# A change to a kernel

A Trainium2 kernel in raw Bass. Each change is traced through the code before it is run; then its result is given, and at the end why.

## The inputs

The reference program's inputs, by name, type and shape:

~~~text
x: float32 [8, 1024, 512]
cond_1024: float32 [8, 512]
L0_cond_base_layer: float32 [512, 512]
L0_cond_w1: float32 [512, 512]
L0_cond_b1: float32 [512]
L0_cond_w2: float32 [512, 8192]
L0_cond_b2: float32 [8192]
L0_cond_ln_g: float32 [512]
L0_cond_ln_b: float32 [512]
L1_cond_weight: float32 [512, 512]
~~~

## The kernel

This version passes the check below. Parts that the changes do not touch are left out, as marked.

~~~python
from contextlib import ExitStack
import concourse.bass as bass
from concourse import mybir
ALU = mybir.AluOpType
ACT = mybir.ActivationFunctionType
F32 = mybir.dt.float32
F32R = mybir.dt.float32r
P = 128
B = 8
T = 1024
D = 512
RANK = 8
KC = D // P
HALVES = 2
TH = T // HALVES
UNITS = 16
STORED = 5
BANKS = 4
RTMP = 2
LN_EPS = 1e-5
D_EPS = 1e-8
YS_SCALE = float(D) ** -0.5
STREAMS = 7
PAIRS = 4
RAW = 6
X_RING = 4
Q_RING = 8
FAST = (1, 3, 4, 5, 6, 7)
STEPS = (("a11", "b11", 0, True), ("a12", "b21", 2, True), ("s2", "t2", 0, False), ("s3", "t3", 2, True),
         ("s1", "t1", 0, False), ("s4", "b22", 0, False), ("a22", "t4", 2, False))
X_QUARTER = {"b11": (0, 0), "b21": (0, 1), "b12": (1, 0), "b22": (1, 1)}
X_LAST = {(0, 0): "t1", (0, 1): "t4", (1, 0): "t3", (1, 1): "b22", "sum": "t2"}
X_HOME = {"b11": (0, 0), "b21": (0, 1), "b22": (1, 1), "t1": (0, 0), "t3": (1, 0), "t4": (0, 1), "t2": "sum"}
X_LOADS = (((1, 0), (0, 0), (0, 1), (1, 1)), ((0, 0), (0, 1), (1, 0), (1, 1)))
Q_HOME = {"a11": (0, 0), "a12": (0, 1), "a22": (1, 1), "s2": (0, 0), "s3": (1, 0), "s4": (0, 1), "s1": "sum"}
ORDER = (1, 3, 0, 5, 6, 7)
NO = {b: i for i, b in enumerate(ORDER)}
FIRST = 3
PAIR = (2, 4)
PAIR_SLOT = {"b11": 0, "b21": 1, "t2": 2, "t3": 3, "t1": 4, "b22": 0, "t4": 1}
PAIR_T = ("b11", "b21", "t2", "t1", "t3", "b22", "t4")
PAIR_S = ("s1", "s3", "s2", "s4")
LATE_AT = {(3, 4): (5, 0), (3, 5): (5, 1), (3, 6): (5, 2), (4, 0): (5, 3), (4, 4): (6, 0), (4, 5): (6, 1),
           (4, 6): (6, 2), (5, 0): (6, 3), (5, 5): (7, 0), (5, 6): (7, 1), (6, 0): (7, 2), (6, 1): (7, 3)}
W2_AFTER = {(1, 2): 7, ("pair", 1): 5, ("pair", 4): 4}
W2_HOME = (0, 1, 2, 3, 4, 5, 6, 0, 1, 2, 3, 4, 0, 1, 2, 3)
def cond_residual_kernel(nc, xT, condp, w0T, w0n, w1n, wm, w2u, b2q, out):
    ctx = ExitStack()
    with ctx:
        def sb(name, shape, dt=F32):
            return ctx.enter_context(nc.sbuf_tensor(name, shape, dt))
        def sem(name):
            return ctx.enter_context(nc.semaphore(name))
        base = sb("base", [P, STORED, KC, D])
        w0s = sb("w0s", [P, 2, KC, D], F32R)
        qs = sb("qs", [P, Q_RING, 2, D], F32R)
# ... lines 57 to 84 left out
        d_row = nc.dram_tensor("d_row", (P, KC), F32).ap()
# ... lines 86 to 94 left out
        def pair_t(x):
            at = PAIR_SLOT[x]
            return xs[:, at] if at < X_RING else qs[:, 6:8]
        def w0_quarter(i, j):
            return w0raw[:, 2 * j:2 * j + 2, 2 * P * i:2 * P * i + 2 * P]
        s_raw = {"s1": s1_raw, "s3": w0_quarter(1, 0), "s2": w0_quarter(0, 0), "s4": w0_quarter(0, 1)}
        def w1_part(i, j, k):
            return w1s[:, 2 * i + k, 2 * P * j:2 * P * j + 2 * P]
        def pair_block(o, j):
            return base[:, PAIR[0] - 1:PAIR[1]:PAIR[1] - PAIR[0], o, 2 * P * j:2 * P * j + 2 * P]
# ... lines 105 to 108 left out
        tiles = [ctx.enter_context(nc.psum_tensor(f"tile{i}", [P, D], F32)) for i in range(BANKS)]
        acc2 = ctx.enter_context(nc.psum_tensor("acc2", [P, D], F32))
        spare = ctx.enter_context(nc.psum_tensor("spare", [P, D], F32))
        aux = [ctx.enter_context(nc.psum_tensor(f"aux{i}", [P, D], F32)) for i in range(2)]
# ... lines 113 to 179 left out
        t3_added = sem("t3_added")
# ... lines 181 to 195 left out
        EARLY = FIRST * KC
# ... lines 197 to 241 left out
        def x_raw(b, home):
            return raw[raw_at[b, home]]
        def raw_loaded(engine, b, home):
            engine.wait_ge(x_loaded[raw_at[b, home]], 16 * raw_loads[b, home])
        def x_slot(b, x):
            return xs[:, x_op[b, x] % X_RING]
        def q_slot(b, q):
            return qs[:, q_op[b, q] % Q_RING]
        def q_raw(b, home):
            if home == "sum":
                return q_sum[:]
            i, j = home
            return base[:, (b - 1) % STORED, 2 * j:2 * j + 2, 2 * P * i:2 * P * i + 2 * P]
        def late_fast(b):
            return KC * len([f for f in FAST if STORED <= f <= b])
        def keep(b, cc):
            return (b - 1) * KC + cc + 1
        def rs_free(engine, b, kc):
            if b == 0:
                return
            if b > FIRST:
                engine.wait_ge(r_used, 3 * b)
            elif kc < KC - 1:
                engine.wait_ge(r_used, 3 * (b - 1) + kc + 1)
            else:
                engine.wait_ge(tile_done, b * KC)
        block = ctx.enter_context(nc.Block())
        @block.sync
        def _(sp):
            def load_w2(unit):
                at = W2_HOME[unit]
                if at in W2_HOME[:unit]:
                    sp.wait_ge(acc2_steps, max(u for u in range(unit) if W2_HOME[u] == at) + 1)
                elif at == 5:
                    sp.wait_ge(h_turned, 1)
                elif at == 6:
                    sp.wait_ge(h_done, 1)
                sp.dma_start(streams[at], w2u[unit]).then_inc(w2_loaded[at], 16)
            def load_x(b, h, cp):
                at = raw_at[b, (h, cp)]
                if raw_after[b, (h, cp)]:
                    sp.wait_ge(x_lo, raw_after[b, (h, cp)])
                else:
                    sp.wait_ge(acc2_steps, UNITS)
                sp.dma_start(raw[at], xT[b, h, cp]).then_inc(x_loaded[at], 16)
# ... lines 287 to 298 left out
            sp.dma_start(b2s, b2q).then_inc(b2_loaded, 16)
            sp.wait_ge(t_lo, len(PAIR_T))
            sp.dma_start(w0nat, w0n).then_inc(w0n_loaded, 16)
            def store_block(b, name, slot):
                h, oh = int(name[2]) - 1, int(name[1]) - 1
                sp.wait_ge(block_out, dve_no[b, name, 1])
                sp.dma_start(out[b, h, oh], pairs[:, slot]).then_inc(stored[slot], 16)
# ... lines 306 to 330 left out
        def _(pool):
# ... lines 332 to 343 left out
            for c in range(2):
                for g in range(2):
                    for q in range(2):
                        src = ident[:, q * 64:(q + 1) * 64].rearrange("p (r b) -> p r b", b=B)[:, :, 4 * g:4 * g + 4]
                        dst = perm[:, 2 * c + g].rearrange("p (u v r b) -> p u v r b", u=2, v=2, b=4)
                        for i in range(2):
                            at = dst[:, q, i] if c else dst[:, i, q]
                            nc.gpsimd.tensor_copy(at, src).then_inc(perm_ready, 1)
            def add_t3(b):
                raw_loaded(pool, b, (1, 0))
                nc.gpsimd.dma_start(x_raw(b, (1, 0)), xT[b, 1, 1], accum_op=ALU.add).then_inc(t3_added, 16)
            def add_t1(b):
                pool.wait_ge(x_lo, x_op[b, "b11"] + 1)
                pool.wait_ge(x_stepped, 2 * FAST.index(b) + 1)
                nc.gpsimd.dma_start(x_raw(b, (0, 0)), xT[b, 1, 0], accum_op=ALU.add).then_inc(t1_added, 16)
            def masked(b):
                if b < 4:
                    pool.wait_ge(squared, 1)
                else:
                    pool.wait_ge(squared, 2)
                if b == 2:
                    pool.wait_ge(tile_done, EARLY)
                elif b > 2:
                    pool.wait_ge(ac_done, keep(b - 2, KC - 1))
                nc.gpsimd.tensor_scalar(amk[:, b % 2], asq[:, b // 4].bitcast(F32), mask[:, 0, b % 4:b % 4 + 1], None,
                                        ALU.mult).then_inc(amk_ready, 1)
            pool.wait_ge(mask_ready, 1)
            masked(0)
            masked(1)
            masked(2)
            add_t3(1)
            masked(3)
            add_t1(1)
            masked(4)
            add_t3(3)
            masked(5)
            add_t1(3)
            masked(6)
            add_t3(4)
            add_t1(4)
            add_t3(5)
            masked(7)
            add_t1(5)
            add_t3(6)
            add_t1(6)
            add_t3(7)
            add_t1(7)
        @block.scalar
        def _(act):
            nc.scalar.dma_start(w0raw[:, 0], w0T[:, 0]).then_inc(w0_loaded[0], 16)
            act.wait_ge(pool_step, 1)
            nc.scalar.activation(lns[:, 15, 0:1], ones[:, 0:1], ACT.Sqrt)
            def w0_high(kc):
                act.wait_ge(w0_eyed, kc + 1)
                nc.scalar.copy(w0s[:, 0, kc], w0raw[:, kc]).then_inc(w0_hi, 1)
            def r_high(b, kc):
                act.wait_ge(r_eyed, b * KC + kc + 1)
                rs_free(act, b, kc)
                nc.scalar.copy(rs[:, kc, 0], rtmp[:, kc % RTMP]).then_inc(r_hi, 1)
            def evacuate_base(b, chunks=range(KC)):
                for cc in chunks:
                    act.wait_ge(tile_done, b * KC + cc + 1)
                    nc.scalar.copy(base[:, ORDER[b] - 1, cc, :], tiles[cc][:]).then_inc(bank_free, 1)
            def w1_square(kc):
                act.wait_ge(w1_loaded[kc], 16)
                nc.scalar.activation(w1sq[:, kc], w1s[:, kc], ACT.Square).then_inc(w1sq_ready, 1)
            w0_high(0)
            r_high(0, 0)
            w1_square(0)
            act.wait_ge(ln_step, 5)
            nc.scalar.activation(lns[:, 12, 0:B], lns[:, 2, 0:B], ACT.Sqrt).then_inc(ln_root, 1)
            w1_square(1)
            w0_high(1)
            r_high(0, 1)
            w1_square(2)
            w1_square(3)
            w0_high(2)
            r_high(0, 2)
            w0_high(3)
            r_high(0, 3)
            act.wait_ge(d2_done, 1)
            nc.scalar.copy(d2_rows, aux[1][:, 0:P]).then_inc(d2_copied, 1)
# ... lines 426 to 431 left out
            nc.scalar.dma_start(d_row, dinv[:, ORDER[0]]).then_inc(d_gathered, 16)
            r_high(1, 0)
            r_high(1, 1)
            evacuate_base(0, (0, 1))
            act.wait_ge(z_ready, 1)
# ... lines 437 to 444 left out
            def pair_scale(x, i, j):
                for k in range(2):
                    for g, batch in enumerate(PAIR):
                        nc.scalar.activation(pair_raw[x][:, k, 2 * P * g:2 * P * g + 2 * P], w1_part(i, j, k), ACT.Copy,
                                             scale=ys[:, batch, 2 * i + k:2 * i + k + 1]).then_inc(t_scaled, 1)
            def t_high(x):
                nc.scalar.copy(pair_t(x)[:, 0], pair_raw[x]).then_inc(t_hi, 1)
            def pair_evacuate(name, j, oh, h):
                for m in range(2):
                    act.wait_ge(pair_done, 2 * j + m + 1)
                    nc.scalar.copy(pair_block(2 * oh + m, h),
                                   tiles[m][:].rearrange("p (g n) -> p g n", g=2)).then_inc(pair_copied, 1)
# ... lines 457 to 486 left out
            pair_evacuate("c", 4, 1, 1)
            def x_high(b, x):
                home = X_HOME[x] if b in FAST else x
                if b in FAST and x in ("t2", "t4"):
                    act.wait_ge(x_stepped, 2 * FAST.index(b) + (1 if x == "t2" else 2))
                elif b in FAST and x[0] == "t":
                    act.wait_ge(t3_added if x == "t3" else t1_added, 16 * (FAST.index(b) + 1))
                else:
                    raw_loaded(act, b, home)
                if x_op[b, x] >= X_RING:
                    act.wait_ge(tile_done, x_used[x_op[b, x] - X_RING])
                nc.scalar.copy(x_slot(b, x)[:, 0], x_raw(b, home)).then_inc(x_hi, 1)
            def squared_rows(to, g, bank, n):
                act.wait_ge(perm_done, n)
                nc.scalar.copy(to[:, g], bank[:]).then_inc(squared, 1)
            def q_high(b, q):
                if b == 0:
                    act.wait_ge(tile_done, EARLY - KC + q + 1)
                    src = tiles[q][:]
                elif b in FAST:
                    if Q_HOME[q] == "sum" or q[0] == "s":
                        act.wait_ge(q_stepped, 4 * FAST.index(b) + {"s1": 1, "s3": 2, "s2": 3, "s4": 4}[q])
                    elif b < STORED:
                        act.wait_ge(p_summed, keep(b, KC - 1))
                    else:
                        act.wait_ge(late_kept, late_fast(b) - (2 if q == "a11" else 0))
                    src = q_raw(b, Q_HOME[q])
                else:
                    act.wait_ge(p_summed, keep(b, q))
                    src = base[:, b - 1, q, :]
                if q_op[b, q] >= Q_RING:
                    act.wait_ge(tile_done, q_used[q_op[b, q] - Q_RING])
                to = q_slot(b, q)[:, 0]
                if b in FAST:
                    to = to.rearrange("p (k n) -> p k n", k=2)
                nc.scalar.copy(to, src).then_inc(p_hi, 1)
            def r_scaled_ahead(b, kc):
                act.wait_ge(r_lo, NO[b] * KC + kc + 1 - RTMP)
                nc.scalar.activation(rtmp[:, kc % RTMP], w1s[:, kc], ACT.Copy,
                                     scale=ys[:, b, kc:kc + 1]).then_inc(r_scaled, 1)
# ... lines 527 to 531 left out
            pair_evacuate("c12", 5, 0, 1)
            r_scaled_ahead(STORED, 0)
            r_scaled_ahead(STORED, 1)
            act.wait_ge(c_done, 1)
            nc.scalar.copy(c_part, aux[1][64:128, :]).then_inc(c_halved, 1)
# ... lines 537 to 541 left out
            squared_rows(csq, 1, aux[0], 4)
            x_high(0, (0, 0))
            x_high(0, (0, 1))
            for cc in range(KC):
                q_high(0, cc)
            def evacuate_out(b, h, o):
                slot = 2 * h + o // 2
                act.wait_ge(tile_done, tile_no[b, h, o])
                if o % 2 == 0 and b > 0:
                    act.wait_ge(stored[slot], 16 * b)
                nc.scalar.activation(pairs[:, slot, o % 2], tiles[o][:], ACT.Copy,
                                     scale=dts[:, b, o:o + 1]).then_inc(bank_free, 1)
                alone = (b, slot) == (B - 1, PAIRS - 1)
                if o % 2 == 1 or alone:
                    part = slice(o % 2, o % 2 + 1) if alone else slice(0, 2)
                    act.wait_ge(bank_free, act_no[b, h, o])
                    nc.scalar.dma_start(out[b, h, o // 2, :, part], pairs[:, slot, part]).then_inc(stored[slot], 16)
            def evacuate_block(b, name, j, slot, oh):
                for m in range(2):
                    act.wait_ge(tile_done, tile_no[b, j, m])
                    if m == 0:
                        act.wait_ge(stored[slot], 16 * b)
                    o = 2 * oh + m
                    by = dts_neg if name in ("c", "c12") else dts
                    nc.scalar.activation(pairs[:, slot, m], tiles[m][:], ACT.Copy,
                                         scale=by[:, b, o:o + 1]).then_inc(bank_free, 1)
            def keep_late(b, j):
                if (b, j) in LATE_AT:
                    n, cc = LATE_AT[b, j]
                    act.wait_ge(ac_done, keep(n, cc))
                    nc.scalar.copy(base[:, (n - 1) % STORED, cc], ranks[cc][:]).then_inc(late_kept, 1)
            def plain_batch(b):
                n = b + 1
                x_high(b, (1, 0))
                if b > 0:
                    r_high(NO[STORED], 0)
                    r_high(NO[STORED], 1)
                evacuate_out(b, 0, 0)
                x_high(b, (1, 1))
                if b > 0:
                    r_scaled_ahead(STORED, 2)
                    r_scaled_ahead(STORED, 3)
                evacuate_out(b, 0, 1)
                if b > 0:
                    r_high(NO[STORED], 2)
                    r_high(NO[STORED], 3)
                evacuate_out(b, 0, 2)
                evacuate_out(b, 0, 3)
                q_high(n, "a11")
                q_high(n, "a12")
                x_high(n, "b11")
                evacuate_out(b, 1, 0)
                x_high(n, "b21")
                evacuate_out(b, 1, 1)
                q_high(n, "s2")
                q_high(n, "s3")
                evacuate_out(b, 1, 2)
                evacuate_out(b, 1, 3)
            def store_last_quarter(b):
                act.wait_ge(bank_free, act_no[b, "c12", 1])
                nc.scalar.dma_start(out[b, 1, 0], pairs[:, 3]).then_inc(stored[3], 16)
            def fast_batch(b):
                n = b + 1
                late = n + 1 if STORED <= n < B - 1 else None
                keep_late(b - 1, 6)
                if b - 1 not in FAST:
                    x_high(b, "t2")
                    q_high(b, "s1")
                evacuate_block(b, "a", 0, 0, 0)
                x_high(b, "t3")
                q_high(b, "s4")
                q_high(b, "a22")
                keep_late(b, 0)
                if late:
                    r_high(NO[late], 0)
                    r_high(NO[late], 1)
                x_high(b, "t1")
                keep_late(b, 1)
                if late:
                    r_scaled_ahead(late, 2)
                    r_scaled_ahead(late, 3)
                if b == B - 2:
                    q_high(n, "a11")
                    q_high(n, "a12")
                x_high(b, "b22")
                evacuate_block(b, "b", 2, 1, 1)
                if late:
                    r_high(NO[late], 2)
                    r_high(NO[late], 3)
                x_high(b, "t4")
                if n not in FAST:
                    if n < B:
                        q_high(n, 0)
                        q_high(n, 1)
                    evacuate_block(b, "c", 4, 2, 1)
                    if n < B:
                        x_high(n, (0, 0))
                        q_high(n, 2)
                        q_high(n, 3)
                        x_high(n, (0, 1))
                    evacuate_block(b, "c12", 5, 3, 0)
                    store_last_quarter(b)
                    return
                if b < B - 2:
                    q_high(n, "a11")
                x_high(n, "b11")
                evacuate_block(b, "c", 4, 2, 1)
                x_high(n, "b21")
                keep_late(b, 4)
                if b < B - 2:
                    q_high(n, "a12")
                evacuate_block(b, "c12", 5, 3, 0)
                store_last_quarter(b)
                x_high(n, "t2")
                q_high(n, "s2")
                q_high(n, "s3")
                q_high(n, "s1")
                keep_late(b, 5)
                if STORED < n + 2 < B:
                    r_scaled_ahead(n + 2, 0)
                    r_scaled_ahead(n + 2, 1)
            for b in range(B):
                if b in FAST:
                    fast_batch(b)
                else:
                    plain_batch(b)
        @block.vector
        def _(dve):
            small = [0]
            def step(instruction):
                small[0] += 1
                instruction.then_inc(ln_step, 1)
                dve.wait_ge(ln_step, small[0])
            turn = [0]
            def d_next(instruction):
                turn[0] += 1
                instruction.then_inc(d_step, 1)
                dve.wait_ge(d_step, turn[0])
            def row(i, n=KC * B):
                return lns[:, i, 0:n]
            def by_chunk(i):
                return lns[:, i].rearrange("p (k b) -> p k b", k=KC)
            def turned(i):
                return aux[0][:, i * P:(i + 1) * P].rearrange("p (k c) -> p k c", k=KC)[:, :, 0:B]
            def over_chunks(i):
                return lns[:, i, 0:B].rearrange("p (k b) -> p k b", k=1).to_broadcast([P, KC, B])
            def over_partitions(i):
                return row(i, B).rearrange("p (b o) -> p b o", o=1)
            dve.wait_ge(cond_loaded, 16)
            step(nc.vector.tensor_reduce(over_partitions(14), cond.rearrange("p k b -> p b k"),
                                         mybir.AxisListType.X, ALU.add))
            nc.vector.tensor_scalar(ys[:].rearrange("p b k -> p k b"), cond, YS_SCALE, None,
                                    ALU.mult).then_inc(ys_ready, 1)
            dve.wait_ge(ys_ready, 1)
# ... lines 696 to 698 left out
            dve.wait_ge(sum_done, 1)
            step(nc.vector.tensor_scalar(row(0, B), aux[0][:, 0:B], 1.0 / D, None, ALU.mult))
            step(nc.vector.tensor_tensor(by_chunk(1), cond, over_chunks(0), ALU.subtract))
            nc.vector.tensor_tensor(row(5), row(1), row(1), ALU.mult).then_inc(ln_step, 1)
# ... lines 703 to 706 left out
            def add_two(kc):
                dve.wait_ge(w0_loaded[kc], 16)
                blk = w0raw[:, kc, kc * P:(kc + 1) * P]
                nc.vector.scalar_tensor_tensor(blk, ident[:], 2.0, blk, ALU.mult, ALU.add).then_inc(w0_eyed, 1)
            def w0_low(kc):
                dve.wait_ge(w0_hi, kc + 1)
                nc.vector.tensor_tensor(w0s[:, 1, kc], w0raw[:, kc], w0s[:, 0, kc].bitcast(F32),
                                        ALU.subtract).then_inc(w0_lo, 1)
            def r_scale(b, kc):
                n = b * KC + kc
                slot = rtmp[:, kc % RTMP]
                if n >= RTMP:
                    dve.wait_ge(r_lo, n + 1 - RTMP)
                scaled = nc.vector.tensor_scalar(slot, w1s[:, kc], ys[:, ORDER[b], kc:kc + 1], None, ALU.mult)
                if b == 0:
                    scaled.then_inc(r_eyed, 1)
                    return
                scaled.then_inc(r_scaled, 1)
                r_eye(b, kc)
            def r_eye(b, kc):
                n = b * KC + kc
                slot = rtmp[:, kc % RTMP]
                dve.wait_ge(r_scaled, n - KC + 1)
                blk = slot[:, kc * P:(kc + 1) * P]
                nc.vector.scalar_tensor_tensor(blk, ident[:], dinv[:, ORDER[b], kc:kc + 1], blk, ALU.mult,
                                               ALU.add).then_inc(r_eyed, 1)
            def r_low(b, kc):
                dve.wait_ge(r_hi, b * KC + kc + 1)
                nc.vector.tensor_tensor(rs[:, kc, 1], rtmp[:, kc % RTMP], rs[:, kc, 0].bitcast(F32),
                                        ALU.subtract).then_inc(r_lo, 1)
            def r_build(b):
                r_scale(b, 0)
                r_scale(b, 1)
                r_low(b, 0)
                r_scale(b, 2)
                r_low(b, 1)
                r_scale(b, 3)
                r_low(b, 2)
                r_low(b, 3)
# ... lines 746 to 805 left out
            nc.vector.tensor_reduce(mask[:, 0], sel3.rearrange("p q b -> p b q"), mybir.AxisListType.X,
                                    ALU.add).then_inc(mask_ready, 1)
            nc.vector.tensor_scalar(dts_neg[:], dts[:], -1.0, None, ALU.mult).then_inc(dts_turned, 1)
            dve.wait_ge(dts_turned, 1)
            def t_low(x):
                dve.wait_ge(t_hi, PAIR_T.index(x) + 1)
                nc.vector.tensor_tensor(pair_t(x)[:, 1], pair_raw[x], pair_t(x)[:, 0].bitcast(F32),
                                        ALU.subtract).then_inc(t_lo, 1)
            def pair_eyes(x, i):
                for k in range(2):
                    for g, batch in enumerate(PAIR):
                        blk = pair_raw[x][:, k, 2 * P * g + P * k:2 * P * g + P * k + P]
                        nc.vector.scalar_tensor_tensor(blk, ident[:], dinv[:, batch, 2 * i + k:2 * i + k + 1], blk,
                                                       ALU.mult, ALU.add).then_inc(t_eyed, 1)
            def pair_less(x, i, j, what):
                for k in range(2):
                    for g, batch in enumerate(PAIR):
                        cols = slice(2 * P * g, 2 * P * g + 2 * P)
                        nc.vector.scalar_tensor_tensor(pair_raw[x][:, k, cols], w1_part(i, j, k),
                                                       ys[:, batch, 2 * i + k:2 * i + k + 1], pair_raw[what][:, k, cols],
                                                       ALU.mult, ALU.subtract).then_inc(t_stepped, 1)
            def pair_add(name, j, copied, oh, h):
                for m in range(2):
                    dve.wait_ge(pair_done, 2 * j + m + 1)
                    dve.wait_ge(pair_copied, copied + m + 1)
                    to = pair_block(2 * oh + m, h)
                    nc.vector.tensor_tensor(to, tiles[2 + m][:].rearrange("p (g n) -> p g n", g=2), to,
                                            ALU.add).then_inc(pair_added, 1)
# ... lines 834 to 866 left out
            t_low("t4")
            dve.wait_ge(t_lo, len(PAIR_T))
            r_build(2)
            pair_add("c22", 3, 4, 1, 1)
            def fix_first(cc):
                dve.wait_ge(w0n_loaded, 16)
                blk = w0nat[:, cc, cc * P:(cc + 1) * P]
                nc.vector.scalar_tensor_tensor(blk, ident[:], 2.0, blk, ALU.mult, ALU.add).then_inc(first_fixed, 1)
                dve.wait_ge(first_fixed, 3 * cc + 1)
                dve.wait_ge(d_spread, 16)
                blk = w0nat[:, cc].rearrange("p (k q) -> p k q", k=KC)
                nc.vector.tensor_tensor(blk, d_rows_all.rearrange("p (q k) -> p k q", k=KC), blk,
                                        ALU.mult).then_inc(first_fixed, 1)
                dve.wait_ge(first_fixed, 3 * cc + 2)
                dve.wait_ge(bank_free, cc + 1)
                nc.vector.tensor_tensor(base[:, 0, cc], base[:, 0, cc], w0nat[:, cc], ALU.add).then_inc(first_fixed, 1)
            def x_low(b, x):
                home = X_HOME[x] if b in FAST else x
                dve.wait_ge(x_hi, x_op[b, x] + 1)
                nc.vector.tensor_tensor(x_slot(b, x)[:, 1], x_raw(b, home), x_slot(b, x)[:, 0].bitcast(F32),
                                        ALU.subtract).then_inc(x_lo, 1)
            def x_sums(b):
                x_sums_first(b)
                x_sums_last(b)
            def x_sums_first(b):
                if raw_after[b, "sum"]:
                    dve.wait_ge(x_lo, raw_after[b, "sum"])
                raw_loaded(dve, b, (0, 0))
                dve.wait_ge(t3_added, 16 * (FAST.index(b) + 1))
                nc.vector.tensor_tensor(x_raw(b, "sum"), x_raw(b, (1, 0)), x_raw(b, (0, 0)),
                                        ALU.add).then_inc(x_stepped, 1)
            def x_sums_last(b):
                dve.wait_ge(x_stepped, 2 * FAST.index(b) + 1)
                dve.wait_ge(x_lo, x_op[b, "b21"] + 1)
                nc.vector.tensor_tensor(x_raw(b, (0, 1)), x_raw(b, (0, 1)), x_raw(b, "sum"),
                                        ALU.add).then_inc(x_stepped, 1)
            def q_sums_first(b):
                if b < STORED:
                    dve.wait_ge(p_summed, keep(b, KC - 1))
                a11, a21, a22 = [q_raw(b, k) for k in ((0, 0), (1, 0), (1, 1))]
                nc.vector.tensor_tensor(q_raw(b, "sum"), a22, a21, ALU.subtract).then_inc(q_stepped, 1)
                nc.vector.tensor_tensor(a21, a11, a21, ALU.subtract).then_inc(q_stepped, 1)
            def q_sums_last(b):
                n = 4 * FAST.index(b)
                a11, a12 = q_raw(b, (0, 0)), q_raw(b, (0, 1))
                dve.wait_ge(q_stepped, n + 1)
                nc.vector.scalar_tensor_tensor(a11, q_raw(b, "sum"), -1.0, a11, ALU.mult,
                                               ALU.subtract).then_inc(q_stepped, 1)
                dve.wait_ge(q_stepped, n + 3)
                nc.vector.scalar_tensor_tensor(a12, a12, -1.0, a11, ALU.mult,
                                               ALU.subtract).then_inc(q_stepped, 1)
            def columns(to, by):
                return nc.vector.tensor_tensor(to[:].rearrange("p k (r b) -> p k r b", b=B),
                                               aux[0][:, 0:KC * 64].rearrange("p (k r b) -> p k r b", k=KC, b=B),
                                               by[:].rearrange("p b (k o) -> p k o b", o=1)
                                               .to_broadcast([P, KC, RANK, B]), ALU.mult)
# ... lines 923 to 931 left out
            columns(dib, dinv).then_inc(cols_ready, 1)
            fix_first(0)
            dve.wait_ge(c_halved, 1)
            nc.vector.tensor_tensor(ct, aux[1][0:64, :], c_part, ALU.add).then_inc(c_step, 1)
            dve.wait_ge(c_hi, 1)
            nc.vector.tensor_tensor(csp[64:128, :], ct, csp[0:64, :].bitcast(F32), ALU.subtract).then_inc(c_lo, 1)
            fix_first(1)
            x_low(0, (0, 0))
            x_low(0, (0, 1))
            def p_sum(b, cc):
                if b == ORDER[0]:
                    dve.wait_ge(first_fixed, 3 * cc + 3)
                dve.wait_ge(ac_done, keep(b, cc))
                if b in PAIR:
                    dve.wait_ge(pair_copied, 8)
                    dve.wait_ge(pair_added, 6)
                else:
                    dve.wait_ge(bank_free, NO[b] * KC + cc + 1)
                nc.vector.tensor_tensor(base[:, b - 1, cc, :], ranks[cc][:], base[:, b - 1, cc, :],
                                        ALU.add).then_inc(p_summed, 1)
            def q_low(b, q):
                dve.wait_ge(p_hi, q_op[b, q] + 1)
                to, hi = q_slot(b, q)[:, 1], q_slot(b, q)[:, 0].bitcast(F32)
                if b in FAST:
                    src = q_raw(b, Q_HOME[q])
                    to, hi = [a.rearrange("p (k n) -> p k n", k=2) for a in (to, hi)]
                else:
                    src = tiles[q][:] if b == 0 else base[:, b - 1, q, :]
                nc.vector.tensor_tensor(to, src, hi, ALU.subtract).then_inc(p_lo, 1)
            def finish_block(b, name, j, part, slot, oh):
                for m in range(2):
                    dve.wait_ge(tile_done, tile_no[b, j, m])
                    dve.wait_ge(bank_free, act_no[b, part, m])
                    to = pairs[:, slot, m]
                    o = 2 * oh + m
                    by = dts_neg if name == "c22" else dts
                    nc.vector.scalar_tensor_tensor(to, tiles[2 + m][:], by[:, b, o:o + 1], to, ALU.mult,
                                                   ALU.add).then_inc(block_out, 1)
            for cc in range(KC):
                q_low(0, cc)
            def plain_batch(b):
                n = b + 1
                x_low(b, (1, 0))
                if b > 0:
                    r_eye(NO[STORED], 0)
                    r_eye(NO[STORED], 1)
                    r_low(NO[STORED], 0)
                    r_low(NO[STORED], 1)
                x_low(b, (1, 1))
                if b == 0:
                    fix_first(2)
                    fix_first(3)
                else:
                    r_eye(NO[STORED], 2)
                    r_eye(NO[STORED], 3)
                    r_low(NO[STORED], 2)
                    r_low(NO[STORED], 3)
                for cc in range(KC):
                    p_sum(n, cc)
                q_sums_first(n)
                q_low(n, "a11")
                q_low(n, "a12")
                q_sums_last(n)
                x_low(n, "b11")
                x_low(n, "b21")
                x_sums(n)
                q_low(n, "s2")
                q_low(n, "s3")
                for cc in range(KC):
                    p_sum(n + 1, cc)
            def fast_pair(b):
                n = b + 1
                if b < B - 2:
                    if n >= STORED:
                        dve.wait_ge(late_kept, late_fast(n))
                    q_low(n, "a11")
                x_low(n, "b11")
                x_sums_first(n)
                if b < B - 2:
                    q_sums_first(n)
                finish_block(b, "c22", 3, "c", 2, 1)
                x_low(n, "b21")
                x_sums_last(n)
                if b < B - 2:
                    q_low(n, "a12")
                    q_sums_last(n)
                if (b, 5) in LATE_AT:
                    x_low(n, "t2")
                    q_low(n, "s2")
                    q_low(n, "s3")
                    q_low(n, "s1")
                    finish_block(b, "c21", 6, "b", 1, 1)
                else:
                    finish_block(b, "c21", 6, "b", 1, 1)
                    x_low(n, "t2")
                    q_low(n, "s2")
                    q_low(n, "s3")
                    q_low(n, "s1")
            def fast_batch(b):
                n = b + 1
                late = n + 1 if STORED <= n < B - 1 else None
                if b - 1 not in FAST:
                    x_low(b, "t2")
                    q_low(b, "s1")
                if late:
                    r_eye(NO[late], 0)
                    r_eye(NO[late], 1)
                    r_low(NO[late], 0)
                    r_low(NO[late], 1)
                finish_block(b, "c11", 1, "a", 0, 0)
                x_low(b, "t3")
                if late:
                    r_eye(NO[late], 2)
                    r_eye(NO[late], 3)
                x_low(b, "t1")
                if late:
                    r_low(NO[late], 2)
                    r_low(NO[late], 3)
                q_low(b, "s4")
                q_low(b, "a22")
                if b == B - 2:
                    dve.wait_ge(late_kept, late_fast(n))
                    q_sums_first(n)
                    q_low(n, "a11")
                    q_low(n, "a12")
                    q_sums_last(n)
                x_low(b, "b22")
                x_low(b, "t4")
                if n in FAST:
                    fast_pair(b)
                    return
                if n < B:
                    q_low(n, 0)
                    q_low(n, 1)
                finish_block(b, "c22", 3, "c", 2, 1)
                if n < B:
                    x_low(n, (0, 0))
                    q_low(n, 2)
                    q_low(n, 3)
                    x_low(n, (0, 1))
                finish_block(b, "c21", 6, "b", 1, 1)
            for b in range(B):
                if b in FAST:
                    fast_batch(b)
                else:
                    plain_batch(b)
        @block.tensor
        def _(pe):
            pe.wait_ge(pool_step, 1)
            def warm_up(n):
                for _ in range(n):
                    nc.tensor.matmul(tiles[BANKS - 1][:, 0:P], ones[:], ones[:], start=True, stop=True)
            def narrow(at, small, wide, ready=None):
                for kc in range(KC):
                    if ready:
                        pe.wait_ge(ready, kc + 1)
                    for g in range(KC):
                        last = nc.tensor.matmul(aux[1][32 * g:32 * g + 32, at * P:(at + 1) * P], small[:, kc],
                                                wide[:, kc, g * P:(g + 1) * P], start=kc == 0, stop=kc == KC - 1,
                                                skip_group_check=True)
                return last
# ... lines 1093 to 1101 left out
            def w2_unit():
                u = units[0]
                units[0] += 1
                pe.wait_ge(hz_ready, u // 4 + 1)
                pe.wait_ge(w2_loaded[W2_HOME[u]], 16 * W2_HOME[:u + 1].count(W2_HOME[u]))
                for g in range(4):
                    last = nc.tensor.matmul(acc2[32 * g:32 * g + 32, :], hz[:, u // 4, u % 4], streams[W2_HOME[u]][:, g, :],
                                            start=u == 0, stop=True, skip_group_check=True)
                last.then_inc(acc2_steps, 1)
            def first_base(between):
                for kc in range(KC):
                    for u, v in ((0, 0), (1, 0), (0, 1)):
                        if (u, v) == (0, 0):
                            pe.wait_ge(w0_hi, kc + 1)
                            pe.wait_ge(r_hi, kc + 1)
                        elif v:
                            pe.wait_ge(r_lo, kc + 1)
                        else:
                            pe.wait_ge(w0_lo, kc + 1)
                        for cc in range(KC):
                            last = nc.tensor.matmul(tiles[cc][:], w0s[:, u, kc, cc * P:(cc + 1) * P], rs[:, kc, v],
                                                    start=kc == 0 and (u, v) == (0, 0),
                                                    stop=kc == KC - 1 and (u, v) == (0, 1))
                            if kc == KC - 1 and v:
# ... lines 1126 to 1145 left out
            def rank_free(b, cc):
                if b > STORED:
                    pe.wait_ge(late_kept, late_fast(b - 1) - KC + cc + 1)
                elif b > 1:
                    pe.wait_ge(p_summed, keep(b - 1, cc))
                elif cc == KC - 1:
                    pe.wait_ge(first_fixed, 3 * KC)
            def rank_tile(b, cc, start=True):
                pe.wait_ge(amk_ready, b + 1)
                return nc.tensor.matmul((ranks[cc] if b else tiles[cc])[:], amk[:, b % 2, cc * P:(cc + 1) * P],
                                        csq[:, b // 4], start=start, stop=True)
            def rank(b, cc):
                rank_free(b, cc)
                rank_tile(b, cc).then_inc(ac_done, 1)
            def late_base(b, cc):
                rank_free(b, cc)
                cols = slice(cc * P, (cc + 1) * P)
                for kc in range(KC):
                    if cc == 0:
                        pe.wait_ge(r_lo, NO[b] * KC + kc + 1)
                    for u, v in ((0, 0), (0, 1), (1, 0)):
                        last = nc.tensor.matmul(ranks[cc][:], w0s[:, u, kc, cols], rs[:, kc, v],
                                                start=kc == 0 and (u, v) == (0, 0), stop=False)
                if cc == KC - 1:
                    last.then_inc(r_used, 3)
                rank_tile(b, cc, start=False).then_inc(ac_done, 1)
            def permute(bank, which, rows):
                nc.tensor.matmul(bank[:], perm[:, which], rows, start=True, stop=True).then_inc(perm_done, 1)
# ... lines 1174 to 1188 left out
            def with_w2(b, kc):
                if (b, kc) == (1, 0):
                    pe.wait_ge(consts_ready, 3)
                for _ in range(W2_AFTER.get((b, kc), 0)):
                    w2_unit()
                if (b, kc) == ("pair", len(STEPS) - 1):
                    pe.wait_ge(ab_ready, 1)
                    for c in range(KC):
                        last = nc.tensor.transpose(aux[0][:, c * 64:(c + 1) * 64], ab[0:64, c * P:(c + 1) * P],
                                                   ident[0:64, 0:64])
                    last.then_inc(bt_done, 1)
            def pair_left(q, u, k, m):
                if q[0] == "s":
                    return qs[:, PAIR_S.index(q), u, 2 * P * k + P * m:2 * P * k + P * m + P]
                i, j = int(q[1]) - 1, int(q[2]) - 1
                return w0s[:, u, 2 * j + k, 2 * P * i + P * m:2 * P * i + P * m + P]
# ... lines 1205 to 1250 left out
            for kc in range(KC):
# ... lines 1252 to 1254 left out
                for cc in range(KC):
# ... lines 1256 to 1261 left out
                    for u, v in ((0, 0), (0, 1), (1, 0)):
                        last = nc.tensor.matmul(tiles[cc][:], w0s[:, u, kc, cols], rs[:, kc, v],
                                                start=kc == 0 and (u, v) == (0, 0), stop=False)
                    if kc == KC - 1:
                        rank_tile(0, cc, start=False).then_inc(tile_done, 1)
                    elif cc == KC - 1:
                        last.then_inc(r_used, 1)
                with_chain(kc)
            def bank_ready(b, j, m):
                at = j + m
                if b == 0:
                    pe.wait_ge(p_lo, at + 1)
                elif b - 1 in FAST:
                    pe.wait_ge(*((bank_free, act_no[b - 1, "c12", at]) if at < 2
                                 else (block_out, dve_no[b - 1, "c21", at - 2])))
                else:
                    pe.wait_ge(bank_free, act_no[b - 1, 1, at])
            def plain_batch(b):
                n = b + 1
                for h in range(HALVES):
                    for o in range(KC):
                        if h == 0:
                            bank_ready(b, o, 0)
                        else:
                            pe.wait_ge(bank_free, act_no[b, 0, o])
                        cols = slice(o * P, (o + 1) * P)
                        for cc in range(KC):
                            if o == 0:
                                pe.wait_ge(x_lo, x_op[b, (h, cc // 2)] + 1)
                                if h == 0:
                                    pe.wait_ge(p_lo, q_op[b, cc] + 1)
                            for u, v in ((0, 0), (0, 1), (1, 0)):
                                last = nc.tensor.matmul(tiles[o][:], q_slot(b, cc)[:, u, cols],
                                                        x_slot(b, (h, cc // 2))[:, v, cc % 2],
                                                        start=cc == 0 and (u, v) == (0, 0),
                                                        stop=cc == KC - 1 and (u, v) == (1, 0))
                        last.then_inc(tile_done, 1)
                        if h == 0:
                            rank(n, o)
                        elif h == 1:
                            rank(n + 1, o)
            given = {2: "a", 3: "c11", 4: "b", 5: "c", 6: "c22"}
            def fast_batch(b):
                n = b + 1
                for j, (q, x, bank, opens) in enumerate(STEPS):
                    pe.wait_ge(x_lo, x_op[b, x] + 1)
                    pe.wait_ge(p_lo, q_op[b, q] + 1)
                    for m in range(2):
                        if j < 2:
                            bank_ready(b, bank, m)
                        elif bank == 0:
                            pe.wait_ge(bank_free, act_no[b, given[j], m])
                        else:
                            pe.wait_ge(block_out, dve_no[b, given[j], m])
                        for k in range(2):
                            cols = slice(k * 2 * P + m * P, k * 2 * P + (m + 1) * P)
                            for u, v in ((0, 0), (0, 1), (1, 0)):
                                last = nc.tensor.matmul(tiles[bank + m][:], q_slot(b, q)[:, u, cols],
                                                        x_slot(b, x)[:, v, k],
                                                        start=opens and k == 0 and (u, v) == (0, 0),
                                                        stop=k == 1 and (u, v) == (1, 0), skip_group_check=True)
                        last.then_inc(tile_done, 1)
                    if (b, j) in LATE_AT:
                        late_base(*LATE_AT[b, j])
            for b in range(B):
                if b in FAST:
                    fast_batch(b)
                else:
                    plain_batch(b)
def kernel(**inputs):
    import numpy as np
    import concourse.bacc as bacc
    from concourse.bass_utils import run_bass_kernel_spmd
    def chunked(a):
        return np.ascontiguousarray(a.reshape(KC, P, -1).transpose(1, 0, 2))
    def columns(a):
        return np.ascontiguousarray(a.reshape(KC, P).T)
# ... lines 1339 to 1357 left out
    aps = {k: nc.dram_tensor(f"in_{k}", v.shape, F32, kind="ExternalInput").ap() for k, v in arrays.items()}
    out = nc.dram_tensor("out", (B, HALVES, 2, P, 2, TH), F32, kind="ExternalOutput").ap()
# ... lines 1360 to 1363 left out
~~~

## The check

Each version is built for the chip and then run in the instruction-level simulator with its race detector on. The run must end, and the outputs must be finite and agree with the reference within bounds. A version can fail by a data race, a semaphore race, a deadlock, NaN or inf, wrong values, a read of memory that it has not written, or a refusal by the build. The simulator fills memory that was never written with NaN and refuses most reads of bytes that still belong to an earlier tile.

## Change 1, to the kernel above

~~~diff
--- before.py
+++ after.py
@@ -25,7 +25,7 @@
 RAW = 6
 X_RING = 4
 Q_RING = 8
-FAST = (1, 3, 4, 5, 6, 7)
+FAST = (1, 2, 3, 4, 5, 6, 7)
 STEPS = (("a11", "b11", 0, True), ("a12", "b21", 2, True), ("s2", "t2", 0, False), ("s3", "t3", 2, True),
          ("s1", "t1", 0, False), ("s4", "b22", 0, False), ("a22", "t4", 2, False))
 X_QUARTER = {"b11": (0, 0), "b21": (0, 1), "b12": (1, 0), "b22": (1, 1)}
@@ -40,8 +40,9 @@
 PAIR_SLOT = {"b11": 0, "b21": 1, "t2": 2, "t3": 3, "t1": 4, "b22": 0, "t4": 1}
 PAIR_T = ("b11", "b21", "t2", "t1", "t3", "b22", "t4")
 PAIR_S = ("s1", "s3", "s2", "s4")
-LATE_AT = {(3, 4): (5, 0), (3, 5): (5, 1), (3, 6): (5, 2), (4, 0): (5, 3), (4, 4): (6, 0), (4, 5): (6, 1),
-           (4, 6): (6, 2), (5, 0): (6, 3), (5, 5): (7, 0), (5, 6): (7, 1), (6, 0): (7, 2), (6, 1): (7, 3)}
+LATE_AT = {(2, 4): (5, 0), (2, 5): (5, 1), (2, 6): (5, 2), (3, 0): (5, 3), (3, 5): (6, 0), (3, 6): (6, 1),
+           (4, 4): (6, 2), (4, 5): (6, 3), (5, 5): (7, 0), (5, 6): (7, 1), (6, 0): (7, 2), (6, 1): (7, 3)}
+RIGHT_IN = {2: 5, 3: 6, 5: 7}
 W2_AFTER = {(1, 2): 7, ("pair", 1): 5, ("pair", 4): 4}
 W2_HOME = (0, 1, 2, 3, 4, 5, 6, 0, 1, 2, 3, 4, 0, 1, 2, 3)
 def cond_residual_kernel(nc, xT, condp, w0T, w0n, w1n, wm, w2u, b2q, out):
@@ -374,15 +375,17 @@
             add_t3(1)
             masked(3)
             add_t1(1)
+            add_t3(2)
             masked(4)
+            add_t1(2)
             add_t3(3)
             masked(5)
+            masked(6)
             add_t1(3)
-            masked(6)
             add_t3(4)
+            masked(7)
             add_t1(4)
             add_t3(5)
-            masked(7)
             add_t1(5)
             add_t3(6)
             add_t1(6)
@@ -573,20 +576,10 @@
             def plain_batch(b):
                 n = b + 1
                 x_high(b, (1, 0))
-                if b > 0:
-                    r_high(NO[STORED], 0)
-                    r_high(NO[STORED], 1)
                 evacuate_out(b, 0, 0)
                 x_high(b, (1, 1))
-                if b > 0:
-                    r_scaled_ahead(STORED, 2)
-                    r_scaled_ahead(STORED, 3)
-                evacuate_out(b, 0, 1)
-                if b > 0:
-                    r_high(NO[STORED], 2)
-                    r_high(NO[STORED], 3)
-                evacuate_out(b, 0, 2)
-                evacuate_out(b, 0, 3)
+                for o in range(1, KC):
+                    evacuate_out(b, 0, o)
                 q_high(n, "a11")
                 q_high(n, "a12")
                 x_high(n, "b11")
@@ -602,7 +595,7 @@
                 nc.scalar.dma_start(out[b, 1, 0], pairs[:, 3]).then_inc(stored[3], 16)
             def fast_batch(b):
                 n = b + 1
-                late = n + 1 if STORED <= n < B - 1 else None
+                late = RIGHT_IN.get(b)
                 keep_late(b - 1, 6)
                 if b - 1 not in FAST:
                     x_high(b, "t2")
@@ -629,16 +622,8 @@
                     r_high(NO[late], 2)
                     r_high(NO[late], 3)
                 x_high(b, "t4")
-                if n not in FAST:
-                    if n < B:
-                        q_high(n, 0)
-                        q_high(n, 1)
+                if n == B:
                     evacuate_block(b, "c", 4, 2, 1)
-                    if n < B:
-                        x_high(n, (0, 0))
-                        q_high(n, 2)
-                        q_high(n, 3)
-                        x_high(n, (0, 1))
                     evacuate_block(b, "c12", 5, 3, 0)
                     store_last_quarter(b)
                     return
@@ -657,9 +642,9 @@
                 q_high(n, "s3")
                 q_high(n, "s1")
                 keep_late(b, 5)
-                if STORED < n + 2 < B:
-                    r_scaled_ahead(n + 2, 0)
-                    r_scaled_ahead(n + 2, 1)
+                if n in RIGHT_IN and b > 1:
+                    r_scaled_ahead(RIGHT_IN[n], 0)
+                    r_scaled_ahead(RIGHT_IN[n], 1)
             for b in range(B):
                 if b in FAST:
                     fast_batch(b)
@@ -972,20 +957,9 @@
             def plain_batch(b):
                 n = b + 1
                 x_low(b, (1, 0))
-                if b > 0:
-                    r_eye(NO[STORED], 0)
-                    r_eye(NO[STORED], 1)
-                    r_low(NO[STORED], 0)
-                    r_low(NO[STORED], 1)
                 x_low(b, (1, 1))
-                if b == 0:
-                    fix_first(2)
-                    fix_first(3)
-                else:
-                    r_eye(NO[STORED], 2)
-                    r_eye(NO[STORED], 3)
-                    r_low(NO[STORED], 2)
-                    r_low(NO[STORED], 3)
+                fix_first(2)
+                fix_first(3)
                 for cc in range(KC):
                     p_sum(n, cc)
                 q_sums_first(n)
@@ -1029,10 +1003,13 @@
                     q_low(n, "s1")
             def fast_batch(b):
                 n = b + 1
-                late = n + 1 if STORED <= n < B - 1 else None
+                late = RIGHT_IN.get(b)
                 if b - 1 not in FAST:
                     x_low(b, "t2")
                     q_low(b, "s1")
+                if b == 2:
+                    for cc in range(KC):
+                        p_sum(3, cc)
                 if late:
                     r_eye(NO[late], 0)
                     r_eye(NO[late], 1)
@@ -1049,6 +1026,9 @@
                     r_low(NO[late], 3)
                 q_low(b, "s4")
                 q_low(b, "a22")
+                if b == 2:
+                    for cc in range(KC):
+                        p_sum(4, cc)
                 if b == B - 2:
                     dve.wait_ge(late_kept, late_fast(n))
                     q_sums_first(n)
@@ -1057,18 +1037,10 @@
                     q_sums_last(n)
                 x_low(b, "b22")
                 x_low(b, "t4")
-                if n in FAST:
+                if n < B:
                     fast_pair(b)
                     return
-                if n < B:
-                    q_low(n, 0)
-                    q_low(n, 1)
                 finish_block(b, "c22", 3, "c", 2, 1)
-                if n < B:
-                    x_low(n, (0, 0))
-                    q_low(n, 2)
-                    q_low(n, 3)
-                    x_low(n, (0, 1))
                 finish_block(b, "c21", 6, "b", 1, 1)
             for b in range(B):
                 if b in FAST:
@@ -1296,10 +1268,7 @@
                                                         start=cc == 0 and (u, v) == (0, 0),
                                                         stop=cc == KC - 1 and (u, v) == (1, 0))
                         last.then_inc(tile_done, 1)
-                        if h == 0:
-                            rank(n, o)
-                        elif h == 1:
-                            rank(n + 1, o)
+                        rank(h + 1, o)
             given = {2: "a", 3: "c11", 4: "b", 5: "c", 6: "c22"}
             def fast_batch(b):
                 n = b + 1
@@ -1321,6 +1290,10 @@
                                                         start=opens and k == 0 and (u, v) == (0, 0),
                                                         stop=k == 1 and (u, v) == (1, 0), skip_group_check=True)
                         last.then_inc(tile_done, 1)
+                    if b == 1 and j >= len(STEPS) - KC:
+                        rank(3, j - len(STEPS) + KC)
+                    elif b == 2 and j < KC:
+                        rank(4, j)
                     if (b, j) in LATE_AT:
                         late_base(*LATE_AT[b, j])
             for b in range(B):
~~~

### Trace

1. Hunks in order.
 - `FAST` gains 2, so batch 2 takes the seven-step block path and every `FAST.index` above it moves by one.
 - `LATE_AT` moves the late bases of batches 5 and 6 one batch earlier; `RIGHT_IN = {2: 5, 3: 6, 5: 7}` is new.
 - Pool: `add_t3(2)` and `add_t1(2)` appear; `masked(6)` and `masked(7)` move up.
 - ACT: the plain batch loses `r_high` and `r_scaled_ahead` for batch 5; `fast_batch` takes `late` from `RIGHT_IN`, loses its plain-successor branch, and has a new condition for ahead scaling.
 - DVE: the plain batch loses `r_eye`/`r_low`; batch 2's `p_sum(3)` and `p_sum(4)` move from `plain_batch` into `fast_batch`.
 - PE: plain batch 0 issues `rank(1)` and `rank(2)`; `rank(3)` goes to batch 1 steps 3 to 6, `rank(4)` to batch 2 steps 0 to 3.

2. `ac_done` counts. Is the order on PE still the order `keep` assumes? Batch 0 gives 1..4, then 5..8. Batch 1 gives `rank(3, 0..3)` = 9..12. Batch 2 steps 0..3 give 13..16, then (2,4), (2,5), (2,6), (3,0) give 17..20. Next (3,5), (3,6), (4,4), (4,5) give 21..24, and (5,5), (5,6), (6,0), (6,1) give 25..28. All match `keep`.

3. Reuse of the rank banks. `rank(3, cc)` waits `p_summed` 5..8, from `p_sum(2)` at the end of DVE batch 0. `rank(4, cc)` waits 9..12, from `p_sum(3)` at the head of DVE batch 2. `late_base(5, cc)` waits 13..16, from `p_sum(4)`. `late_base(6, cc)` waits `late_kept` 1..4 and batch 7 waits 5..8. Each overwrite follows its read.

4. Can `p_sum(3)` or `p_sum(4)` stall DVE in a cycle? `p_sum(3)` needs `ac_done` 12, after PE batch 1 step 6. That step needs `block_out` of batch 1's c22, finished in `fast_pair(1)`, earlier on DVE. `p_sum(4)` needs 16, after batch 2 step 3. That step needs t3 low and c11, both earlier in DVE batch 2, and `rank(4, 3)` needs `p_sum(3)`, also earlier. t1, s4 and a22 before `p_sum(4)` need ACT work: t1 reuses the slot of b11, read at step 0. b22 and t4 come after `p_sum(4)`, and PE needs them only at steps 5 and 6. No cycle.

5. The `amk` ring. `masked(4)` waits 8, `masked(5)` 12, `masked(6)` 16, `masked(7)` 20; the two slots are overwritten only after the rank two before. Consumers: `rank(4, 0)` needs `amk_ready` 5, (2,4) needs 6, (3,5) needs 7, (5,5) needs 8.

6. Pool order. `masked(5)` sits behind `add_t1(2)` and `add_t3(3)`, while PE now needs it at (2,4). Could `add_t3(3)` depend on that PE instruction? It waits for the load of x(3,(1,0)). Its raw slot and SP position are in omitted lines. Even if a batch-2 op frees the slot, t2, t3, t1, b22 and t4 can all reach `x_lo` without (2,4): t4's ring slot is freed by step 2, and ACT's `evacuate_block(b, "b", 2, ...)` before it needs step 2. On SP, the same 3-to-4 pattern already has DVE wait `t3_added` in `x_sums_first(n)` before `finish_block(b, "c22", ...)`, so that load must precede the c22 store, and c11 is finished before (2,4). `add_t1(2)` needs `x_lo` of b11 and `x_stepped` 3, both in `fast_pair(1)`. `masked(6)` ahead of `add_t1(3)` needs only step 3 of batch 2. No loop follows from the printed lines.

7. The right operands. Batch 5 is NO 3: `r_scaled_ahead(STORED, 0)` and 1 stay in the prologue, and 2 and 3 are issued in ACT batch 2. `RIGHT_IN[n]` with `b > 1` issues batch 6's at the end of batch 2 and batch 7's at the end of batch 4, once each. Batch 6 part 0 waits `r_lo` 15, reached by `r_low(3, 2)` in DVE batch 2; batch 7 part 0 waits 19, reached in batch 3. `rs_free` for NO 4 needs `r_used` 12: 9 from the first three plus 3 from `late_base(5, 3)` at (3,0). `r_high(4, 0)` comes in batch 3 after `keep_late(3, 0)`. For NO 5 it needs 15, from (4,5), before batch 5. So `rs` holds batch 6 across (3,5)..(4,5) without an overwrite.

8. Does DVE in batch 3 wait on ACT that waits on DVE? `r_low(4, 0)` needs `r_high`, behind evacuation a, t3, s4, a22 and `keep_late(3, 0)`. These need PE step 0 of batch 3 and `late_base(5, 3)`, whose `p_summed` 16 and `amk_ready` 6 are already met; s4's sum was made in `q_sums_last(3)`. In batch 2 the same chain has no `keep_late(2, 0)` entry. It proceeds.

9. `keep_late` is called for (b-1,6), (b,0), (b,1), (b,4), (b,5): every key is covered, in key order, so `late_kept` is 4 after (3,0), 8 after (4,5), 12 after (6,1). Batch 6 is copied to base slot 0 from (3,5), after batch 1's operands were consumed: PE waited on `p_lo` for them before that matmul. Batch 5's slot 4 is new at (2,4); aliases of base are in omitted lines, but printed users such as `fix_first` end in batch 0 and are ordered through `first_fixed`.

10. The 1-to-2 and 2-to-3 transitions. (1,5) is not in `LATE_AT`, so DVE finishes c21 of batch 1 before t2 of batch 2. PE needs t2 only at step 2 of batch 2, so order holds. `q_high(2, "a11")` waits `p_summed` 8, from batch 0; `q_high(3, "a11")` waits 12, `q_high(4, "a11")` 16, both produced in DVE batch 2 before ACT's need blocks anything.

11. Output. Batch 2 now uses `stored[slot]` once per slot through c11, c21, c22 and c12, so `16 * b` still counts one store per batch. The `tile_no`, `act_no`, `dve_no`, `x_op` and `q_op` tables and SP's order are omitted; nothing printed ties them to the old `FAST`. The late copies and rank ops use counters of their own, so they add nothing to `bank_free` or `tile_done`.

12. PE matmuls complete in program order, as the Trainium skill's TensorE page states, so `ac_done` and `tile_done` thresholds cover earlier PE reads. Riskiest new dependency: `masked(5)` behind `add_t3(3)` feeding (2,4); it closes because DVE's `dve.wait_ge(t3_added, ...)` in `x_sums_first` stands before c22 and nothing on that path needs (2,4). The forecast is a pass, with residual doubt over the omitted SP order and tables.

Verdict before the run: it passes the check (chance of passing: 85 in 100).

### Result

The version passed the check.

## Why change 1 passed

A near version failed with a semaphore race:

~~~text
SemaphoreRace: DVE (I-1327) waits for semaphore $186 t3_added >= 16, which can be met by Pool (I-244) (incremented it to 16) and also by Pool (I-249) (incremented it to 32): on hardware the wait may pass after either.
~~~

From that version to this one:

~~~diff
--- before.py
+++ after.py
@@ -26,5 +26,5 @@
 X_RING = 4
 Q_RING = 8
-FAST = tuple(range(1, B))
+FAST = (1, 2, 3, 4, 5, 6, 7)
 STEPS = (("a11", "b11", 0, True), ("a12", "b21", 2, True), ("s2", "t2", 0, False), ("s3", "t3", 2, True),
          ("s1", "t1", 0, False), ("s4", "b22", 0, False), ("a22", "t4", 2, False))
@@ -375,6 +375,6 @@
             add_t3(1)
             masked(3)
+            add_t1(1)
             add_t3(2)
-            add_t1(1)
             masked(4)
             add_t1(2)
~~~

The easiest break is the shared `t3_added`: every `add_t3` raises it by 16, and batch 2 adds one more. `x_sums_first(1)` waits `16 * (FAST.index(b) + 1)`, which is 16. In this version `add_t1(1)` stands before `add_t3(2)` on Pool, and its `pool.wait_ge(x_stepped, 2 * FAST.index(b) + 1)` waits for 1. That increment comes from the sum behind the `t3_added` wait in `x_sums_first(1)`, so Pool cannot issue the second accumulate until DVE has passed it. The chain repeats: `add_t1(2)` waits for `x_stepped` 3 before `add_t3(3)`.

The near version put `add_t3(2)` ahead of `add_t1(1)`, with only `masked(3)` and its own `raw_loaded` wait between it and `add_t3(1)`. Its message names a DVE wait for 16 met at 16 and at 32. The one printed DVE wait on `t3_added` for 16 is that of `x_sums_first(1)`, and the first two increments on Pool are `add_t3(1)` and `add_t3(2)`. Spelling `FAST` as a range gives the same tuple. The ACT wait for t3 is covered too: `add_t3(2)` comes after `x_stepped` 1, and so after the increment that this wait counts.

The rule is stated by the message. The Trainium skill's DMA page adds that two DMAs in flight on one semaphore can satisfy a wait before the first has landed; not run on a chip.

The trace in hindsight. The forecast was right. Step 1 is loose in one point: `LATE_AT` does not move all of batch 6 one batch earlier, since its chunk 2 goes only from (4, 6) to (4, 4). The deciding point was missed, though: step 6 examined Pool order only for a cycle and mentioned that `add_t1(2)` needs `x_stepped 3`, without asking which accumulate can meet a `t3_added` wait. Steps 2 to 5 and 7 to 10 recount correctly, such as `ac_done` 1 to 28 and `r_lo` 15 and 19. Step 6 relied on left-out SP lines, step 11 on left-out tables, and step 4's slot of t1 on the unprinted `x_op`; the pass settles those doubts for the simulator.

To carry over. When a change adds another accumulating DMA to a semaphore that counts several, check for each wait that the next increment is issued only after that wait has passed, or only after the increments that the wait counts, as for the ACT wait here, and find the line that forces it.
